# A change to a kernel

A Trainium2 kernel in Tile. Each change is traced through the code before it is run; then its result is given, and at the end why.

## The inputs

From the reference program:

~~~python
kernel_name = 'mk_adj_resnorm_d4_adj_256_2de995'
~~~

The reference program's inputs, by name, type and shape:

~~~text
x: float32 [3327, 256]
adj: int32 [3327, 3327]
L0_gnn_W_src_w: float32 [256, 256]
L0_gnn_W_src_b: float32 [256]
L0_gnn_W_tgt_w: float32 [256, 256]
L0_gnn_W_tgt_b: float32 [256]
L0_gnn_a_w: float32 [256]
L1_gnn_W: float32 [256, 256]
L1_gnn_a: float32 [512]
L2_gnn_W_fc: float32 [256, 256]
L2_gnn_b_fc: float32 [256]
L2_gnn_w_att: float32 [512]
L2_gnn_b_att: float32 []
L3_gnn_t: float32 []
L3_gnn_W1: float32 [4, 256, 64]
L3_gnn_a1: float32 [4, 128]
L3_gnn_W2: float32 [4, 256, 64]
L3_gnn_a2: float32 [4, 128]
~~~

## The kernel

This version passes the check below. Parts that the changes do not touch are left out, as marked.

~~~python
from contextlib import ExitStack
import concourse.bass as bass
import concourse.tile as tile
from concourse import mybir
from concourse.masks import make_identity
from concourse._compat import with_exitstack
F32 = mybir.dt.float32
BF16 = mybir.dt.bfloat16
I32 = mybir.dt.int32
U32 = mybir.dt.uint32
U16 = mybir.dt.uint16
AF = mybir.ActivationFunctionType
ALU = mybir.AluOpType
AX = mybir.AxisListType
PSUM = bass.MemoryType.PSUM
DRAM = bass.MemoryType.DRAM
P = 128
BANK = 512
SLOPE = 0.2
EPS = 1e-5
BIG = 1e30
KMAX = 56
CHUNK = 64
FIRST = 3
SETS = (5, 9, 12)
LEVELS = {
    5: (56, 38, 34, 32, 28),
    9: (56, 40, 37, 35, 33, 32, 30, 29, 27),
    12: (56, 41, 38, 36, 35, 34, 33, 31, 30, 29, 27, 26),
}
FAR = 1e6
ROW = 260
OWN = 772
# ... lines 34 to 57 left out
):
    nc = tc.nc
    n, dim = x.shape
    nt = -(-n // P)
    kc = dim // P
    heads = l3_w1.shape[0]
    hd = l3_w1.shape[2]
    assert dim == kc * P and heads * hd == dim
    def rows_of(it):
        return min(P, n - it * P)
    ctx.enter_context(nc.allow_non_contiguous_dma(reason="biases as columns, weights by heads"))
    const = ctx.enter_context(tc.tile_pool(name="const", bufs=1))
    nodes = ctx.enter_context(tc.tile_pool(name="nodes", bufs=1))
    small = ctx.enter_context(tc.tile_pool(name="small", bufs=4))
    dram = ctx.enter_context(tc.tile_pool(name="dram", bufs=1, space=DRAM))
    ident = const.tile([P, P], F32, name="ident")
    make_identity(nc, ident)
    minus_half = const.tile([P, 1], F32, name="minus_half")
    nc.vector.memset(minus_half, -0.5)
    h = [nodes.tile([P, dim], F32, name=f"h{it}") for it in range(nt)]
    at_d = dram.tile([nt * P, n], BF16, name="at_d")
    table_d = dram.tile([nt * P, ROW], F32, name="table_d")
    def copy_rows(engine, dst, src):
        rows = dst.shape[0]
        whole = rows // 16 * 16
        for lo, hi in ((0, whole), (whole, rows)):
            if lo < hi:
                engine.dma_start(dst[lo:hi], src[lo:hi])
    def load_weight(work, src, extra, name):
        t = work.tile([P, kc, dim + extra], F32, tag="weight", name=name)
        nc.sync.dma_start(t[:, :, :dim], src.rearrange("(c p) f -> p c f", p=P))
        return t
    def load_row(work, src, name):
        size = src.shape[0]
        t = work.tile([P, size], F32, tag="row_" + name, name=name, bufs=1)
        nc.sync.dma_start(
            t, bass.AP(tensor=src.tensor, offset=src.offset, ap=[[0, P], [1, size]])
        )
        return t
    def load_column(const, src, name):
        t = const.tile([P, kc], F32, name=name)
        nc.sync.dma_start(t, src.rearrange("(c p) -> p c", p=P))
        return t
    def dots(work, dst, weight, row, nh):
        for c in range(kc):
            t = work.tile([P, dim], F32, tag="spread", name="dots", bufs=4)
            nc.vector.tensor_mul(t, weight[:, c, :dim], row)
            nc.vector.tensor_reduce(
                dst[:, c, :], t.rearrange("p (h d) -> p h d", h=nh), axis=AX.X, op=ALU.add
            )
    def attend(it, prob, proj, pool, psum, acc, col, width, copies):
        pn = rows_of(it)
        for g, j0 in enumerate(range(0, nt, 4)):
            js = range(j0, min(j0 + 4, nt))
            ptp = psum.tile([P, 4, P], F32, tag="tp", name="ptp")
            pt = pool.tile([P, 4, P], F32, tag="pt", name="pt", bufs=3)
# ... lines 114 to 128 left out
            for j in js:
                w = rows_of(j)
                nc.tensor.matmul(
# ... lines 132 to 134 left out
                    start=(j == 0),
                    stop=(j == nt - 1),
                )
            yield
    def norm(dst, y, pn):
        stats = small.tile([P, nc.vector.BN_STATS_DIM], F32, tag="stats", name="stats")
        nc.vector.bn_stats(stats[:pn], y)
        mv = small.tile([P, nc.vector.BN_AGGR_DIM], F32, tag="mv", name="mv")
        nc.vector.bn_aggr(mv[:pn], stats[:pn])
        rstd = small.tile([P, 1], F32, tag="rstd", name="rstd")
        nc.vector.tensor_scalar(rstd[:pn], mv[:pn, 1:2], EPS, None, op0=ALU.add)
        nc.gpsimd.tensor_tensor(rstd[:pn], rstd[:pn], minus_half[:pn], op=ALU.pow)
        nc.vector.tensor_scalar(
            dst, y, mv[:pn, 0:1], rstd[:pn], op0=ALU.subtract, op1=ALU.mult
        )
    def residual_norm(work, dst, acc, total, skip, pn):
        inv = small.tile([P, 1], F32, tag="inv", name="inv")
        nc.vector.reciprocal(inv[:pn], total[:pn])
        y = work.tile([P, dim], F32, tag="spread", name="y")
        nc.vector.scalar_tensor_tensor(
            y[:pn], acc, inv[:pn], skip, op0=ALU.mult, op1=ALU.add
        )
        norm(dst, y[:pn], pn)
    sizes = [nt // 4 + (b < nt % 4) for b in range(4)]
    firsts = [sum(sizes[:b]) for b in range(4)]
    blocks = [list(range(f, f + s)) for f, s in zip(firsts, sizes)]
    wide = max(sizes) * P
    assert nt % 2 == 0
    halves = [(0, nt // 2 * P), (nt // 2 * P, n)]
    wider = max(max(SETS), nt // 2) * P
    def cols_of(block):
        return block[0] * P, min(n, (block[-1] + 1) * P)
    def norms(block, ys):
        mv = small.tile([P, len(block), 2], F32, tag="mvs", name="mvs")
        if rows_of(block[-1]) < P:
            nc.vector.memset(mv, 1.0)
        for s, it in enumerate(block):
            pn = rows_of(it)
            stats = small.tile([P, nc.vector.BN_STATS_DIM], F32, tag="stats", name="stats")
            nc.vector.bn_stats(stats[:pn], ys[s][:pn])
            nc.vector.bn_aggr(mv[:pn, s, :], stats[:pn])
            if s == len(block) // 2:
                yield
        yield from scaled(block, ys, mv)
    def scaled(block, ys, mv):
        rstd = small.tile([P, len(block)], F32, tag="rstds", name="rstds")
        nc.vector.tensor_scalar(rstd, mv[:, :, 1], EPS, None, op0=ALU.add)
        nc.gpsimd.tensor_tensor(
            rstd, rstd, minus_half.to_broadcast([P, len(block)]), op=ALU.pow
        )
        yield
        for s, it in enumerate(block):
            pn = rows_of(it)
            nc.vector.tensor_scalar(
                h[it][:pn], ys[s][:pn], mv[:pn, s, 0:1], rstd[:pn, s : s + 1],
                op0=ALU.subtract, op1=ALU.mult,
            )
            if s == len(block) // 2:
                yield
        yield
    def sparse0(lost):
        GROUP, TURNS, LEAD = 8, 11, 4
        starts = [sum(SETS[:s]) for s in range(len(SETS))]
        with ExitStack() as s0:
            const0 = s0.enter_context(tc.tile_pool(name="s_const", bufs=1))
            io0 = s0.enter_context(tc.tile_pool(name="s_io", bufs=2))
            gath = s0.enter_context(tc.tile_pool(name="gath", bufs=1))
            ps0 = s0.enter_context(tc.tile_pool(name="s_ps", bufs=2, space=PSUM))
            assert max(SETS) * P <= 3 * BANK
            s0.enter_context(
                tc.manual_schedule(
# ... lines 206 to 211 left out
            w_tgt = const0.tile([P, kc, dim + 1], F32, name="w_tgt0")
# ... lines 213 to 215 left out
            w_src = const0.tile([P, kc, dim], F32, name="w_src0")
            nc.scalar.dma_start(w_src, w_src_t.rearrange("(c p) f -> p c f", p=P))
            bs_row = load_row(const0, b_src, "bs_row")
            for c in range(kc):
                t = io0.tile([P, dim], F32, tag="hs", name="dots0")
                nc.vector.tensor_mul(t, w_tgt[:, c, :dim], a_row)
                nc.vector.tensor_reduce(w_tgt[:, c, dim : dim + 1], t, axis=AX.X, op=ALU.add)
            nc.vector.tensor_scalar_mul(
                w_tgt[:, :, dim], w_tgt[:, :, dim], SLOPE / (1.0 - SLOPE)
            )
            ones = const0.tile([P, P], F32, name="ones")
            nc.vector.memset(ones, 1.0)
            off_diag = const0.tile([P, P], F32, name="off_diag")
            nc.vector.tensor_scalar(off_diag, ident, -1.0, 1.0, op0=ALU.mult, op1=ALU.add)
            rev = const0.tile([P, nt * P], U16, name="rev")
            for lo, hi in halves:
                hi = -(-hi // P) * P
                rev_i = io0.tile([P, nt * P // 2], I32, tag="adj_i", name="rev_i")
                nc.gpsimd.iota(
                    rev_i[:, : hi - lo], pattern=[[-1, hi - lo]], base=n - lo,
                    channel_multiplier=0,
                )
                nc.vector.tensor_copy(rev[:, lo:hi], rev_i[:, : hi - lo])
            own_i = const0.tile([P, nt], U32, name="own_i")
            for s, size in enumerate(SETS):
                nc.gpsimd.iota(
                    own_i[:, starts[s] : starts[s] + size], pattern=[[P, size]], base=0,
                    channel_multiplier=1,
                )
            own_f = const0.tile([P, nt], F32, name="own_f")
# ... lines 246 to 248 left out
            for s, size in enumerate(SETS):
                lo, hi = starts[s] * P, min(n, (starts[s] + size) * P)
                own_d.append(dram.tile([size * P, OWN], F32, name=f"own{s}_d"))
                copy_rows(nc.gpsimd, own_d[s][: hi - lo, dim : 2 * dim], x[lo:hi, :])
            def own_rows(it):
                s = max(s for s in range(len(SETS)) if starts[s] <= it)
                at0 = (it - starts[s]) * P
                return own_d[s][at0 : at0 + P, :]
            def columns_of(it):
                pn = rows_of(it)
                xt = io0.tile([P, kc, P], F32, tag="xt", name="xt", bufs=4)
                nc.sync.dma_start(xt[:, :, :pn], x_t_p[:, :, it * P : it * P + pn])
                return xt, pn
            def project(p, xt, pn, weight):
                for k in range(kc):
                    nc.tensor.matmul(
                        p[:pn, : weight.shape[2]], xt[:, k, :pn], weight[:, k, :],
                        start=(k == 0), stop=(k == kc - 1),
                    )
            def targets(it):
                xt, pn = columns_of(it)
                row = io0.tile([P, ROW], F32, tag="row", name="row", bufs=3)
                nc.vector.memset(row[:, dim:], 0.0)
                if pn < P:
                    nc.vector.memset(row[:, :dim], 0.0)
                    nc.vector.memset(row[:, dim : dim + 1], -FAR)
                pt = ps0.tile([P, BANK], F32, tag="acc", name="pt")
                project(pt, xt, pn, w_tgt)
                yield
                nc.vector.tensor_add(row[:pn, :dim], pt[:pn, :dim], bt_row[:pn])
                nc.scalar.copy(row[:pn, dim : dim + 1], pt[:pn, dim : dim + 1])
                nc.scalar.dma_start(table_d[it * P : (it + 1) * P, :], row)
                nc.scalar.dma_start(own_rows(it)[:, 2 * dim :], row)
                yield
            def sources(it):
                xt, pn = columns_of(it)
                pss = ps0.tile([P, BANK], F32, tag="ps", name="pss", bufs=1)
                project(pss, xt, pn, w_src)
                yield
                minus = io0.tile([P, dim], F32, tag="minus", name="minus")
                if pn < P:
                    nc.vector.memset(minus, 0.0)
                    nc.scalar.dma_start(own_rows(it)[pn:, dim : 2 * dim], minus[pn:])
                nc.vector.scalar_tensor_tensor(
                    minus[:pn], pss[:pn, :dim], -1.0, bs_row[:pn],
                    op0=ALU.mult, op1=ALU.subtract,
                )
                nc.scalar.dma_start(own_rows(it)[:, :dim], minus)
                yield
            lists_d = [
                dram.tile([size * P, KMAX + 2], U32, name=f"lists{s}_d")
                for s, size in enumerate(SETS)
            ]
            sums_d = [
                dram.tile([size * P, dim], F32, name=f"sums{s}_d") for s, size in enumerate(SETS)
            ]
            len_c = nt * P // CHUNK
            def neighbours(s):
                size = SETS[s]
                keys = io0.tile([P, max(SETS)], F32, tag="keys", name="keys")
                ranks = io0.tile([P, max(SETS)], F32, tag="ranks", name="ranks")
                ranks_i = io0.tile([P, max(SETS)], U32, tag="ranks_i", name="ranks_i")
                key_rows = ps0.tile([P, max(SETS) * P], F32, tag="keys", name="key_rows", bufs=1)
                payloads = []
                of_rows = iter(())
                for t in range(size):
# ... lines 315 to 317 left out
                    cand = io0.tile([P, len_c, 8], F32, tag="cand", name="cand")
                    sums = io0.tile([P, 4], F32, tag="sums", name="sums")
                    if pn < P:
                        nc.vector.memset(sums, 0.0)
                    for b, (lo, hi) in enumerate(halves):
                        w, padded = hi - lo, -(-(hi - lo) // P) * P
                        adj_i = io0.tile([P, nt * P // 2], I32, tag="adj_i", name="adj_i")
                        copy_rows(nc.sync, adj_i[:pn, :w], adj[it * P : it * P + pn, lo:hi])
                        v = io0.tile([P, wider], U16, tag="num", name="num")
# ... lines 327 to 330 left out
                        nc.vector.scalar_tensor_tensor(
                            v[:pn, :w], adj_i[:pn, :w], 0.0, rev[:pn, lo:hi],
                            op0=ALU.not_equal, op1=ALU.mult, accum_out=sums[:pn, b : b + 1],
                        )
                        if lo <= it * P < hi:
                            at0 = it * P - lo
                            own_v = v[:, at0 : at0 + P]
                            junk = io0.tile([P, P], F32, tag="junk", name="junk")
                            nc.vector.scalar_tensor_tensor(
                                junk, own_v, -1.0, ident, op0=ALU.mult, op1=ALU.mult,
                                accum_out=sums[:, 2:3],
                            )
                            nc.vector.tensor_mul(own_v, own_v, off_diag)
                        chunks = padded // CHUNK
                        for c in range(chunks):
                            if c == chunks // 2:
                                next(of_rows if b else before, None)
                                yield
                            nc.vector.max(
                                cand[:, lo // CHUNK + c, :], v[:, c * CHUNK : (c + 1) * CHUNK]
                            )
                        yield
                    few = io0.tile([P, FIRST * len_c + 8], F32, tag="few", name="few")
                    nc.vector.tensor_copy(
                        few[:, : FIRST * len_c].rearrange("p (c f) -> p c f", f=FIRST),
                        cand[:, :, :FIRST],
                    )
                    nc.vector.max(few[:, FIRST * len_c :], cand[:, :, FIRST:])
                    found = io0.tile([P, KMAX], F32, tag="found", name="found")
                    for r in range(0, KMAX, 8):
                        nc.vector.max(found[:, r : r + 8], few)
                        if r + 8 < KMAX:
                            nc.vector.match_replace(
                                out=few, in_to_replace=found[:, r : r + 8], in_values=few,
                                imm_value=0.0,
                            )
                    yield
                    nc.vector.tensor_reduce(
                        sums[:, 3:4], found, axis=AX.X, op=ALU.add, negate=True
                    )
                    nc.vector.tensor_reduce(lost[:, it : it + 1], sums, axis=AX.X, op=ALU.add)
                    payload = io0.tile([P, KMAX + 2], U32, tag=f"pay{t}", name="payload", bufs=1)
                    nc.vector.tensor_scalar(
                        payload[:, :KMAX], found, -1.0, float(n), op0=ALU.mult, op1=ALU.add
                    )
                    nc.vector.tensor_copy(payload[:, KMAX : KMAX + 1], own_i[:, it : it + 1])
                    nc.vector.tensor_scalar_mul(
                        payload[:, KMAX + 1 :], sums[:, 2:3], -1.0
                    )
                    payloads.append(payload)
                    junk = io0.tile([P, P], F32, tag="junk", name="junk")
                    count = io0.tile([P, 1], F32, tag="count", name="count")
                    nc.vector.tensor_scalar(
                        junk[:, :KMAX], found, 0.0, 0.0, op0=ALU.is_gt, op1=ALU.add,
                        accum_out=count,
                    )
                    nc.vector.scalar_tensor_tensor(
                        keys[:, t : t + 1], count, 4096.0, own_f[:, it : it + 1],
                        op0=ALU.mult, op1=ALU.subtract,
                    )
                    key_diag = io0.tile([P, P], F32, tag="key_diag", name="key_diag")
                    nc.vector.tensor_scalar_mul(key_diag, ident, keys[:, t : t + 1])
                    nc.tensor.matmul(
                        key_rows[:, t * P : (t + 1) * P], ones, key_diag, start=True, stop=True
                    )
                    yield
# ... lines 397 to 399 left out
                for t in range(size):
                    junk = io0.tile([P, wider], U16, tag="num", name="junk2")
                    nc.vector.tensor_scalar(
                        junk[:, : size * P], key_rows[:, : size * P], keys[:, t : t + 1], 0.0,
                        op0=ALU.is_gt, op1=ALU.add, accum_out=ranks[:, t : t + 1],
                    )
                nc.vector.tensor_copy(ranks_i[:, :size], ranks[:, :size])
# ... lines 407 to 410 left out
            def write_list(s, t):
                ranks_i, payloads = placed[s]
                nc.gpsimd.indirect_dma_start(
                    out=lists_d[s][:, :],
                    out_offset=bass.IndirectOffsetOnAxis(ap=ranks_i[:, t : t + 1], axis=0),
                    in_=payloads[t][:, :], in_offset=None,
                )
            def read_lists(s):
                lst = io0.tile([P, max(SETS), KMAX + 2], U32, tag="lst", name="lst")
                nc.gpsimd.dma_start(
                    lst[:, : SETS[s], :], lists_d[s].rearrange("(t p) k -> p t k", p=P)
                )
                listed[s] = lst
            tiles = [(s, t) for s, size in enumerate(SETS) for t in range(size)]
            places = {key: LEVELS[SETS[key[0]]][key[1]] for key in tiles}
# ... lines 426 to 431 left out
            def gather(q):
                (s, t), k0, k1 = parts[q]
                if k0 == 0:
                    entry = held[s, t] = {"g": []}
                    lst = listed[s][:, t, :]
                    own = io0.tile([P, OWN], F32, tag="own", name="own_of", bufs=4)
                    nc.gpsimd.indirect_dma_start(
                        out=own[:, :], out_offset=None, in_=own_d[s][:, :],
                        in_offset=bass.IndirectOffsetOnAxis(ap=lst[:, KMAX : KMAX + 1], axis=0),
                    )
                    entry["lst"], entry["own"] = lst, own
                entry = held[s, t]
                g = gath.tile([P, GROUP, ROW], F32, tag=f"g{q % TURNS}", name="g")
                for k in range(k0, k1):
                    nc.gpsimd.indirect_dma_start(
                        out=g[:, k - k0, :], out_offset=None, in_=table_d[:, :],
                        in_offset=bass.IndirectOffsetOnAxis(
                            ap=entry["lst"][:, k : k + 1], axis=0
                        ),
                    )
                    if k % 2 and between:
                        between.pop(0)()
                entry["g"].append(g)
            def lay_out(q):
                (s, t), _, _ = parts[q]
                entry = held[s, t]
                both = entry["both"] = ps0.tile([P, 2, dim], F32, tag="both", name="both")
                nc.scalar.copy(both[:, 0, :], entry["own"][:, :dim])
                nc.scalar.copy(both[:, 1, :], a_row)
            def largest(y, rows, minus_src, m):
                nc.vector.tensor_tensor(
                    y, rows, minus_src[:, None, :].to_broadcast([P, m, dim]), op=ALU.max
                )
            def weighted(y, sc, a):
                nc.vector.scalar_tensor_tensor(
                    y, y, 1.0, a, op0=ALU.mult, op1=ALU.mult, accum_out=sc
                )
            shares = []
            def add_shares():
                while shares:
                    shares.pop(0)()
            def score(q):
                (s, t), k0, k1 = parts[q]
                entry = held[s, t]
                own, g, kt = entry["own"], entry["g"][k0 // GROUP], places[s, t]
                minus_src, a = entry["both"][:, 0, :], entry["both"][:, 1, :]
                y_own = None
                if k0 == 0:
                    sc = entry["sc"] = io0.tile([P, KMAX + 1], F32, tag="sc", name="sc", bufs=3)
                    if kt < KMAX:
                        at = nt + starts[s] + t
                        nc.vector.tensor_scalar(
                            lost[:, at : at + 1], entry["lst"][:, kt : kt + 1], float(n), None,
                            op0=ALU.is_lt,
                        )
                    y_own = io0.tile([P, 1, dim], F32, tag="y_own", name="y_own", bufs=1)
                    largest(y_own, own[:, None, 2 * dim : 3 * dim], minus_src, 1)
                    pen = io0.tile([P, 1], F32, tag="pen", name="pen")
                    nc.vector.tensor_scalar(
                        pen, entry["lst"][:, KMAX + 1 : KMAX + 2], 0.0, -FAR,
                        op0=ALU.is_equal, op1=ALU.mult,
                    )
                sc = entry["sc"]
                ys = []
                for lo in range(k0, k1, 4):
                    m = min(4, k1 - lo)
                    y = io0.tile([P, 4, dim], F32, tag="y0", name="y0")
# ... lines 499 to 503 left out
                if k0 == 0:
                    weighted(y_own[:, 0, :], sc[:, kt : kt + 1], a)
                    shares.append(
                        lambda: nc.vector.scalar_tensor_tensor(
                            sc[:, kt : kt + 1], sc[:, kt : kt + 1], pen,
                            own[:, 3 * dim : 3 * dim + 1], op0=ALU.add, op1=ALU.add,
                        )
                    )
# ... lines 512 to 518 left out
            def combine(s, t):
                add_shares()
                entry = held[s, t]
                kt, sc = places[s, t], entry["sc"]
                top = io0.tile([P, 1], F32, tag="top", name="top")
                nc.vector.tensor_reduce(top, sc[:, : kt + 1], axis=AX.X, op=ALU.max)
                nc.vector.tensor_scalar_mul(top, top, SLOPE - 1.0)
                total = entry["total"] = io0.tile([P, 1], F32, tag="total", name="total")
                w = io0.tile([P, KMAX + 1], F32, tag="w0", name="w0")
                nc.scalar.activation(
                    w[:, : kt + 1], sc[:, : kt + 1], AF.Exp, bias=top, scale=1.0 - SLOPE,
                    accum_out=total,
                )
                acc = entry["acc"] = ps0.tile([P, 2, dim], F32, tag="acc", name="acc0")
                own_row = entry["own"][:, 2 * dim : 3 * dim]
                def scale(rows, k):
                    nc.scalar.activation(rows, rows, AF.Copy, scale=w[:, k : k + 1])
                def add_up(dst, rows, start, stop):
                    nc.tensor.matmul(dst, ident, rows, start=start, stop=stop)
                scale(own_row, kt)
                singles = [own_row]
                groups = [(g, k0, min(GROUP, kt - k0)) for g, k0 in
                          zip(entry["g"], range(0, kt, GROUP))]
                left = kt // 2
                for g, k0, m in groups[-1:] + groups[:-1]:
                    for k in range(m):
# ... lines 545 to 547 left out
                    for k in reversed(range(0, m - 1, 2)):
                        left -= 1
                        add_up(acc, g[:, k : k + 2, :dim], left == kt // 2 - 1, left == 0)
                        while singles:
                            add_up(acc[:, len(singles) - 1, :], singles.pop(), False, False)
            def add_input(s, t):
                entry = held[s, t]
                inv = io0.tile([P, 1], F32, tag="inv0", name="inv0")
                nc.vector.reciprocal(inv, entry["total"])
                y = entry["y"] = io0.tile([P, dim], F32, tag="hs", name="hs")
                nc.vector.scalar_tensor_tensor(
                    y, entry["acc"][:, 0, :], inv, entry["own"][:, dim : 2 * dim],
                    op0=ALU.mult, op1=ALU.add,
                )
                nc.vector.scalar_tensor_tensor(
                    y, entry["acc"][:, 1, :], inv, y, op0=ALU.mult, op1=ALU.add
                )
            def put_back(s, t):
                entry = held.pop((s, t))
                nc.gpsimd.indirect_dma_start(
                    out=sums_d[s][:, :],
                    out_offset=bass.IndirectOffsetOnAxis(
                        ap=entry["lst"][:, KMAX : KMAX + 1], axis=0
                    ),
                    in_=entry["y"][:, :], in_offset=None,
                )
            def take(s):
                for t in range(SETS[s]):
                    it = starts[s] + t
                    pn = rows_of(it)
                    copy_rows(nc.scalar, h[it][:pn], sums_d[s][t * P : t * P + pn, :])
            moments = {}
            def finish_sums(s):
                block = range(starts[s], starts[s] + SETS[s])
                mv = small.tile([P, max(SETS), 2], F32, tag="mv0", name="mv0", bufs=2)
                if rows_of(block[-1]) < P:
                    nc.vector.memset(mv, 1.0)
                for k, it in enumerate(block):
                    pn = rows_of(it)
                    stats = small.tile([P, nc.vector.BN_STATS_DIM], F32, tag="stats", name="stats")
                    nc.vector.bn_stats(stats[:pn], h[it][:pn])
                    nc.vector.bn_aggr(mv[:pn, k, :], stats[:pn])
                rstd = small.tile([P, max(SETS)], F32, tag="rstd0", name="rstd0", bufs=2)
                size = SETS[s]
                nc.vector.tensor_scalar(rstd[:, :size], mv[:, :size, 1], EPS, None, op0=ALU.add)
                moments[s] = mv, rstd
            def finish_root(s):
                rstd = moments[s][1][:, : SETS[s]]
                nc.gpsimd.tensor_tensor(
                    rstd, rstd, minus_half.to_broadcast([P, SETS[s]]), op=ALU.pow
                )
            def finish(s):
                mv, rstd = moments.pop(s)
                for k in range(SETS[s]):
                    it = starts[s] + k
                    pn = rows_of(it)
                    nc.vector.tensor_scalar(
                        h[it][:pn], h[it][:pn], mv[:pn, k, 0:1], rstd[:pn, k : k + 1],
                        op0=ALU.subtract, op1=ALU.mult,
                    )
            first = neighbours(0)
            for it in range(nt):
                for _ in targets(it):
                    pass
                next(first, None)
            for _ in first:
                pass
# ... lines 615 to 621 left out
            def at_step(q, what, *args):
                due.setdefault(q, []).append(lambda: what(*args))
            for q, (key, k0, _) in enumerate(parts):
                if k0 == 0:
                    at_step(max(q - 2, 0), lay_out, q)
            for q, key in ends.items():
                at_step(q + 4, add_input, *key)
# ... lines 629 to 638 left out
            for s in range(1, len(SETS)):
                at = begins[s] - LEAD - 1
                at_step(at, read_lists, s)
                at -= SETS[s] // 4 + 1
                for it in range(SETS[s]):
                    at_step(at, between.append, lambda s=s, it=it: write_list(s, it))
                ahead.append(neighbours(s))
                steps += 6 * SETS[s] + 3
                owed[at] = steps
            for q in range(LEAD):
                gather(q)
            done = 0
            for q in range(len(parts)):
                left = [(d, c) for d, c in owed.items() if d >= q]
                goal = max((-(-(c - done) // (d - q + 1)) for d, c in left), default=0)
                for _ in range(goal):
                    while next(ahead[0], ahead) is ahead:
# ... lines 656 to 664 left out
            for q in sorted(due):
                for what in due[q]:
                    what()
                while between:
                    between.pop(0)()
            assert not between
    def dense0():
        with ExitStack() as l0:
            work = l0.enter_context(tc.tile_pool(name="work0", bufs=2))
            proj0 = l0.enter_context(tc.tile_pool(name="proj0", bufs=1))
            proj = proj0.tile([P, nt, dim], F32, name="proj")
            const0 = l0.enter_context(tc.tile_pool(name="const0", bufs=1))
            big0 = l0.enter_context(tc.tile_pool(name="big0", bufs=1))
            io0 = l0.enter_context(tc.tile_pool(name="io0", bufs=2))
            relus = l0.enter_context(tc.tile_pool(name="relus", bufs=8))
            ps_sc = l0.enter_context(tc.tile_pool(name="ps_sc", bufs=2, space=PSUM))
            ps0 = l0.enter_context(tc.tile_pool(name="ps0", bufs=1, space=PSUM))
# ... lines 682 to 687 left out
            G = 32
            window = const0.tile([P, kc, 2 * G - 1], F32, name="window")
            nc.vector.memset(window, 0.0)
            nc.vector.tensor_copy(window[:, :, G - 1], a_col)
            qa = const0.tile([P, kc], F32, name="qa")
            nc.vector.tensor_scalar_mul(qa, a_col, SLOPE / (1.0 - SLOPE))
            qa_wide = const0.tile([P, kc, BANK], F32, name="qa_wide")
            nc.vector.tensor_copy(qa_wide, qa[:, :, None].to_broadcast([P, kc, BANK]))
            tgt_t = big0.tile([P, kc, n], F32, name="tgt_t")
            x_t_p = x_t.rearrange("(c p) n -> p c n", p=P)
            for j0 in range(0, n, BANK):
                jw = min(BANK, n - j0)
                xt = relus.tile([P, kc, BANK], F32, tag="relu", name="xt")
                nc.sync.dma_start(xt[:, :, :jw], x_t_p[:, :, j0 : j0 + jw])
                for c in range(kc):
                    pg = ps_sc.tile([P, BANK], F32, tag="sc", name="pg")
# ... lines 704 to 714 left out
                for i0 in range(0, jw, P):
                    iw = min(P, jw - i0)
                    pg = ps_sc.tile([P, BANK], F32, tag="sc", name="pr")
# ... lines 718 to 730 left out
            cuts = [min(n, BANK * (banks * s // n_pass)) for s in range(n_pass + 1)]
            widest = max(b - a for a, b in zip(cuts, cuts[1:]))
            width_sc = BANK * -(-widest // BANK)
            def finish0(it, z):
                pn = rows_of(it)
                xr = io0.tile([P, dim], F32, tag="xr", name="xr")
                copy_rows(nc.sync, xr[:pn], x[it * P : it * P + pn, :])
                top = small.tile([P, 1], F32, tag="top", name="top")
                nc.vector.tensor_reduce(top[:pn], z[:pn], axis=AX.X, op=ALU.max, negate=True)
                total = small.tile([P, 1], F32, tag="total", name="total")
                nc.scalar.activation(z[:pn], z[:pn], AF.Exp, bias=top[:pn], accum_out=total[:pn])
                yield
                acc = ps0.tile([P, dim], F32, tag="acc", name="acc0")
                yield from attend(it, z, proj, io0, ps0, acc[:pn], 0, dim, "vs")
                residual_norm(work, h[it][:pn], acc[:pn], total, xr[:pn], pn)
            pending = iter(())
            turn = 0
            for it in range(nt):
                pn = rows_of(it)
                xt = io0.tile([P, kc, P], F32, tag="xti", name="xti")
                nc.sync.dma_start(xt[:, :, :pn], x_t_p[:, :, it * P : it * P + pn])
                src = io0.tile([P, kc, P], F32, tag="src", name="src")
                if pn < P:
                    nc.vector.memset(src, 0.0)
                for c in range(kc):
                    pg = ps0.tile([P, BANK], F32, tag="tp", name="pgs")
# ... lines 757 to 767 left out
                z = io0.tile([P, n], F32, tag="z0", name="z0")
                for lo, hi in zip(cuts, cuts[1:]):
                    width = hi - lo
                    adj_i = io0.tile([P, widest], I32, tag="adj", name="adj_i")
                    copy_rows(nc.sync, adj_i[:pn, :width], adj[it * P : it * P + pn, lo:hi])
                    mask = io0.tile([P, widest], BF16, tag="mask", name="mask")
                    nc.vector.tensor_scalar(
                        mask[:pn, :width], adj_i[:pn, :width], 0, -BIG,
                        op0=ALU.is_equal, op1=ALU.mult,
                    )
                    sc = ps_sc.tile([P, width_sc], F32, tag="sc", name="sc")
                    spans = [(b, min(b + BANK, width)) for b in range(0, width, BANK)]
                    for b0, b1 in spans:
                        for c in range(kc):
                            nc.tensor.matmul(
                                sc[:, b0:b1], qa_wide[:, c, :P], tgt_t[:, c, lo + b0 : lo + b1],
                                start=(c == 0), stop=False, skip_group_check=True,
                            )
                        for c in range(kc):
                            nc.tensor.matmul(
                                sc[:, b0:b1], src[:, c, :], qa_wide[:, c, : b1 - b0],
                                start=False, stop=False, skip_group_check=True,
                            )
                    for q in range(G):
                        groups = [g for g in range(P // G) if g * G + q < pn]
                        for c in range(kc):
                            rs = []
                            for g in groups:
                                i = g * G + q
                                r = relus.tile([P, widest], F32, tag="relu", name="relu")
# ... lines 798 to 802 left out
                                else:
                                    nc.vector.tensor_scalar(
                                        r[:, :width], tgt_t[:, c, lo:hi],
                                        src[:, c, i : i + 1], 0.0, op0=ALU.add, op1=ALU.max,
                                    )
                                turn += 1
                                rs.append(r)
                            for b0, b1 in spans:
                                for g, r in zip(groups, rs):
                                    nc.tensor.matmul(
# ... lines 813 to 816 left out
                                        stop=(c == kc - 1 and q == G - 1),
                                        skip_group_check=True,
                                    )
                        next(pending, None)
                    nc.vector.scalar_tensor_tensor(
                        z[:pn, lo:hi], sc[:pn, :width], 1.0 - SLOPE, mask[:pn, :width],
                        op0=ALU.mult, op1=ALU.add,
                    )
                for _ in pending:
# ... lines 826 to 829 left out
    def layers(rs):
        work = rs.enter_context(tc.tile_pool(name="work", bufs=2))
        feats = rs.enter_context(tc.tile_pool(name="feats", bufs=1))
        rates = rs.enter_context(tc.tile_pool(name="rates", bufs=1))
        edges = rs.enter_context(tc.tile_pool(name="edges", bufs=3))
        turn_p = rs.enter_context(tc.tile_pool(name="turn_p", bufs=1))
        ps = rs.enter_context(tc.tile_pool(name="ps", bufs=1, space=PSUM))
        spare = [0]
        def bank(i):
            return ps.tile([P, BANK], F32, tag=f"b{i}", name=f"acc{i}")
        def misc(banks):
            spare[0] += 1
            i = banks[spare[0] % len(banks)]
            return ps.tile([P, BANK], F32, tag=f"b{i}", name="misc")
        class Layer:
            def __init__(self, name, slot, nh, leaky, load, bias=None):
                self.slot, self.nh, self.leaky, self.bias = slot, nh, leaky, bias
                self.weight = work.tile([P, kc, dim + nh], F32, tag="weight", name=name + "w")
                row_src, row_dst = load(self.weight)
                dots(work, self.weight[:, :, dim : dim + nh], self.weight, row_dst, nh)
                if leaky:
                    self.w_src = work.tile([P, kc, nh], F32, tag="w_src", name="w_src")
                    dots(work, self.w_src, self.weight, row_src, nh)
                    self.rate_d = dram.tile([heads, n], F32, name=f"rate_{slot}{nh}_d")
                self.feat = [None] * nt
                self.rate = [None] * len(blocks)
            def project(self, j, ht, banks):
                pn = rows_of(j)
                nh, width = self.nh, dim // self.nh
                pacc = misc(banks)
                for k in range(kc):
                    nc.tensor.matmul(
                        pacc[:pn, : dim + nh], ht[:, k, :pn], self.weight[:, k, :],
                        start=(k == 0), stop=(k == kc - 1),
                    )
                last = pacc[:pn, dim : dim + nh]
                if self.leaky:
                    f = feats.tile([P, dim + 2 * heads], F32, tag=f"{self.slot}{j}", name="feat")
                    nc.scalar.activation(f[:pn, dim : dim + nh], last, AF.Exp)
                    nc.scalar.activation(
                        f[:pn, dim + nh : dim + 2 * nh], last, AF.Exp, scale=SLOPE - 1.0
                    )
                    for lo in range(0, dim, width):
                        nc.scalar.activation(
                            f[:pn, lo : lo + width], pacc[:pn, lo : lo + width], AF.Copy,
                            scale=f[:pn, dim + lo // width : dim + lo // width + 1],
                        )
                else:
                    f = feats.tile([P, 3, dim + 2], BF16, tag=f"{self.slot}{j}", name="feat3")
                    v = work.tile([P, dim + 1], F32, tag="v", name="v")
                    nc.vector.tensor_add(v[:pn, :dim], pacc[:pn, :dim], self.bias[:pn])
                    nc.scalar.activation(v[:pn, dim : dim + 1], last, AF.Exp)
                    nc.vector.tensor_scalar_mul(v[:pn, :dim], v[:pn, :dim], v[:pn, dim : dim + 1])
                    for s in range(3):
                        nc.scalar.copy(f[:pn, s, : dim + 1], v[:pn])
                        if s < 2:
                            nc.vector.tensor_sub(v[:pn], v[:pn], f[:pn, s, : dim + 1])
                self.feat[j] = f
            def rates_of(self, b, ht, banks):
                c0, c1 = cols_of(blocks[b])
                for lo in range(0, c1 - c0, BANK):
# ... lines 891 to 897 left out
                    row = work.tile([heads, BANK], F32, tag="spread", name="rate_row", bufs=4)
                    nc.scalar.activation(
                        row[: self.nh, : hi - lo], pr[: self.nh, : hi - lo], AF.Exp,
                        scale=1.0 - SLOPE,
                    )
                    nc.sync.dma_start(
                        self.rate_d[: self.nh, c0 + lo : c0 + hi], row[: self.nh, : hi - lo]
                    )
                rate = rates.tile(
# ... lines 907 to 913 left out
            def weigh(self, j, b, at, h_of):
                pn = rows_of(j)
                c0, c1 = cols_of(blocks[b])
                q = self.feat[j][:pn, dim + self.nh + h_of : dim + self.nh + h_of + 1]
                e = edges.tile([P, wide], F32, tag="e", name="e", bufs=8)
                nc.vector.scalar_tensor_tensor(
                    e[:pn, : c1 - c0], self.rate[b][:pn, h_of, : c1 - c0], q,
                    at[:pn, : c1 - c0], op0=ALU.max, op1=ALU.mult,
                )
                return e
        def adjacent(j, b, first=False):
# ... lines 925 to 927 left out
            at = edges.tile([P, wide], BF16, tag="at", name="at")
# ... lines 929 to 931 left out
            at_i = edges.tile([P, wide], I32, tag="e", name="at_i", bufs=8)
# ... lines 933 to 936 left out
        def turn(b, banks):
            ht = turn_p.tile([P, kc, wide], F32, tag="ht", name="ht")
            for it in blocks[b]:
# ... lines 940 to 950 left out
                yield ht, it
        def prepare(nxt, b, banks, normed=True):
            if not normed:
                yield from norms(blocks[b], [h[it] for it in blocks[b]])
            for ht, it in turn(b, banks):
                at0 = (it - blocks[b][0]) * P
                yield
                nxt.project(it, ht[:, :, at0 : at0 + P], banks)
                yield
            if nxt.leaky:
                nxt.rates_of(b, ht, banks)
                yield
        LATER = 4
        pending = []
        def work_off(steps=1):
            while steps and pending:
                if next(pending[0], pending) is pending:
                    pending.pop(0)
                else:
                    steps -= 1
        def work_until(done):
            while not done():
                assert pending
                work_off()
        def one_head(layer, nxt, banks_next):
            for b, block in enumerate(blocks):
# ... lines 977 to 999 left out
                for s, it in enumerate(block):
                    pn = rows_of(it)
                    inv = small.tile([P, 1], F32, tag="inv", name="inv")
# ... lines 1003 to 1008 left out
        def many_heads(layer, nxt, finish):
            pairs = layer.nh // 2
            for b, block in enumerate(blocks):
# ... lines 1012 to 1042 left out
                o = turn_p.tile([P, pairs, wide], F32, tag="ht", name="o")
                sums = edges.tile([P, wide], F32, tag="e", name="sums", bufs=8)
# ... lines 1045 to 1050 left out
        def staged(units, stages):
            last = max(at for _, at in units) + max(lag for lag, _ in stages)
            for step in range(last + 1):
                for lag, what in reversed(stages):
                    for unit, at in units:
                        if at + lag == step:
                            what(unit)
                yield
        def inverses(block, sums, inv):
            full = [s for s, it in enumerate(block) if rows_of(it) == P]
            turned = misc((6, 7))
# ... lines 1062 to 1074 left out
        def below(dst, v):
            nc.scalar.activation(dst, v, AF.Relu, scale=-1.0)
            nc.scalar.activation(dst, dst, AF.Exp, scale=-1.0)
        def finish_hidden(b, o, sums):
            block = blocks[b]
            inv = small.tile([P, max(sizes) * heads], F32, tag="invs", name="invs", bufs=2)
            yield from inverses(block, sums, inv)
            held = {}
            def cols(u):
                return u[0] * P, min((u[-1] + 1) * P, cols_of(block)[1] - cols_of(block)[0])
            def spread(u):
# ... lines 1086 to 1099 left out
                t = held[u[0]] = work.tile(
# ... lines 1101 to 1103 left out
            def scale(u):
                lo, hi = cols(u)
                v, t = o[:, :, lo:hi], held[u[0]][:, :, : hi - lo]
                nc.vector.tensor_tensor(v, v, t, op=ALU.mult)
                below(t, v)
            def elu(u):
                lo, hi = cols(u)
                v, t = o[:, :, lo:hi], held.pop(u[0])[:, :, : hi - lo]
                nc.vector.scalar_tensor_tensor(v, t, -1.0, v, op0=ALU.add, op1=ALU.max)
            def project(u):
                for s in u:
                    l3b.project(block[s], o[:, :, s * P : (s + 1) * P], (6, 7))
# ... lines 1116 to 1121 left out
        def finish_last(b, o, sums):
            block = blocks[b]
            inv = small.tile([P, max(sizes) * heads], F32, tag="invs", name="invs", bufs=2)
            yield from inverses(block, sums, inv)
            mv = small.tile([P, len(block), 2], F32, tag="mvs", name="mvs")
# ... lines 1127 to 1129 left out
            def back(s):
# ... lines 1131 to 1137 left out
                both = work.tile([P, 2, 2 * P], F32, tag="spread", name="both", bufs=4)
# ... lines 1139 to 1153 left out
            def add(s):
                it = block[s]
                pn = rows_of(it)
                v, t = held.pop(s)
                nc.vector.scalar_tensor_tensor(
                    v[:pn], t[:pn], -1.0, v[:pn], op0=ALU.add, op1=ALU.max
                )
                nc.vector.tensor_add(h[it][:pn], v[:pn], h[it][:pn])
                stats = small.tile([P, nc.vector.BN_STATS_DIM], F32, tag="stats", name="stats")
                nc.vector.bn_stats(stats[:pn], h[it][:pn])
                nc.vector.bn_aggr(mv[:pn, s, :], stats[:pn])
# ... lines 1165 to 1170 left out
        heads_at = turn_p.tile([P, heads], F32, name="heads_at")
# ... lines 1172 to 1174 left out
        def load_plain(w, row_src, row_dst):
            def load(t):
                nc.sync.dma_start(t[:, :, :dim], w.rearrange("(c p) f -> p c f", p=P))
                return load_row(work, row_src, "src"), load_row(work, row_dst, "dst")
            return load
        def load_heads(w, a):
            def load(t):
# ... lines 1182 to 1187 left out
                for s, name in enumerate(("src", "dst")):
                    r = work.tile([P, dim], F32, tag="row_" + name, name=name, bufs=1)
# ... lines 1190 to 1221 left out
    lost = nodes.tile([P, 2 * nt], F32, name="lost")
# ... lines 1223 to 1226 left out
    with ExitStack() as fs:
        ps_f = fs.enter_context(tc.tile_pool(name="ps_f", bufs=1, space=PSUM))
        most = small.tile([P, 2], F32, tag="most", name="most")
# ... lines 1230 to 1232 left out
        marks = ps_f.tile([1, 1], F32, name="marks")
        nc.tensor.matmul(marks, most[:, 0:1], most[:, 1:2], start=True, stop=True)
        marks_i = small.tile([1, 1], I32, tag="marks", name="marks_i")
# ... lines 1236 to 1241 left out
def build(arrays):
    import concourse.bacc as bacc
    nc = bacc.Bacc("TRN2", target_bir_lowering=False, num_devices=1)
    args = [
        nc.dram_tensor(name, a.shape, mybir.dt.from_np(a.dtype), kind="ExternalInput").ap()
        for name, a in arrays.items()
    ]
    args.append(
        nc.dram_tensor("out_0_dram", arrays["in_x_dram"].shape, F32, kind="ExternalOutput").ap()
# ... lines 1251 to 1256 left out
    def put(name, turn=lambda a: a):
        return np.ascontiguousarray(turn(np.asarray(inputs[name])))
    def turned(a):
        return a.T
# ... lines 1261 to 1281 left out
def kernel(**inputs):
    from concourse.bass_utils import run_bass_kernel_spmd
    arrays = laid_out(inputs)
    nc = build(arrays)
    r = run_bass_kernel_spmd(nc, [arrays], core_ids=[0])
    return r.results[0]["out_0_dram"]
~~~

## The check

Each version is built for the chip and then run in the instruction-level simulator with its race detector on. The run must end, and the outputs must be finite and agree with the reference within bounds. A version can fail by a data race, a semaphore race, a deadlock, NaN or inf, wrong values, a read of memory that it has not written, or a refusal by the build. The simulator fills memory that was never written with NaN and refuses most reads of bytes that still belong to an earlier tile. Tile gives a tile its slot at its first write; tiles of one tag take their slots in the order in which the code first writes them, while other ready work may be reordered; a deadlock over slots is found when the kernel is built.

## Change 1, to the kernel above

~~~diff
--- before.py
+++ after.py
@@ -20,8 +20,9 @@
 EPS = 1e-5
 BIG = 1e30
 KMAX = 56
-CHUNK = 64
+CHUNK = 104
 FIRST = 3
+BASE = 4096
 SETS = (5, 9, 12)
 LEVELS = {
     5: (56, 38, 34, 32, 28),
@@ -76,7 +77,8 @@
     nc.vector.memset(minus_half, -0.5)
     h = [nodes.tile([P, dim], F32, name=f"h{it}") for it in range(nt)]
     at_d = dram.tile([nt * P, n], BF16, name="at_d")
-    table_d = dram.tile([nt * P, ROW], F32, name="table_d")
+    assert n <= BASE
+    table_d = dram.tile([n + 1, ROW], F32, name="table_d")
     def copy_rows(engine, dst, src):
         rows = dst.shape[0]
         whole = rows // 16 * 16
@@ -232,7 +234,7 @@
                 hi = -(-hi // P) * P
                 rev_i = io0.tile([P, nt * P // 2], I32, tag="adj_i", name="rev_i")
                 nc.gpsimd.iota(
-                    rev_i[:, : hi - lo], pattern=[[-1, hi - lo]], base=n - lo,
+                    rev_i[:, : hi - lo], pattern=[[1, hi - lo]], base=BASE + lo,
                     channel_multiplier=0,
                 )
                 nc.vector.tensor_copy(rev[:, lo:hi], rev_i[:, : hi - lo])
@@ -271,13 +273,12 @@
                 nc.vector.memset(row[:, dim:], 0.0)
                 if pn < P:
                     nc.vector.memset(row[:, :dim], 0.0)
-                    nc.vector.memset(row[:, dim : dim + 1], -FAR)
                 pt = ps0.tile([P, BANK], F32, tag="acc", name="pt")
                 project(pt, xt, pn, w_tgt)
                 yield
                 nc.vector.tensor_add(row[:pn, :dim], pt[:pn, :dim], bt_row[:pn])
                 nc.scalar.copy(row[:pn, dim : dim + 1], pt[:pn, dim : dim + 1])
-                nc.scalar.dma_start(table_d[it * P : (it + 1) * P, :], row)
+                nc.scalar.dma_start(table_d[1 + it * P : 1 + it * P + pn, :], row[:pn])
                 nc.scalar.dma_start(own_rows(it)[:, 2 * dim :], row)
                 yield
             def sources(it):
@@ -303,6 +304,7 @@
                 dram.tile([size * P, dim], F32, name=f"sums{s}_d") for s, size in enumerate(SETS)
             ]
             len_c = nt * P // CHUNK
+            assert all((-(-hi // P) * P - lo) % CHUNK == 0 for lo, hi in halves)
             def neighbours(s):
                 size = SETS[s]
                 keys = io0.tile([P, max(SETS)], F32, tag="keys", name="keys")
@@ -350,12 +352,18 @@
                                 cand[:, lo // CHUNK + c, :], v[:, c * CHUNK : (c + 1) * CHUNK]
                             )
                         yield
-                    few = io0.tile([P, FIRST * len_c + 8], F32, tag="few", name="few")
+                    few = io0.tile([P, FIRST * len_c + 9], F32, tag="few", name="few")
                     nc.vector.tensor_copy(
                         few[:, : FIRST * len_c].rearrange("p (c f) -> p c f", f=FIRST),
                         cand[:, :, :FIRST],
                     )
-                    nc.vector.max(few[:, FIRST * len_c :], cand[:, :, FIRST:])
+                    nc.vector.max(few[:, FIRST * len_c : FIRST * len_c + 8], cand[:, :, FIRST:])
+                    nc.vector.tensor_reduce(
+                        sums[:, 3:4], few[:, : FIRST * len_c + 8], axis=AX.X, op=ALU.add, negate=True
+                    )
+                    lack = few[:, FIRST * len_c + 8 :]
+                    nc.vector.tensor_reduce(lack, sums, axis=AX.X, op=ALU.add)
+                    nc.vector.tensor_scalar_min(lack, lack, float(BASE + n - 1))
                     found = io0.tile([P, KMAX], F32, tag="found", name="found")
                     for r in range(0, KMAX, 8):
                         nc.vector.max(found[:, r : r + 8], few)
@@ -371,7 +379,7 @@
                     nc.vector.tensor_reduce(lost[:, it : it + 1], sums, axis=AX.X, op=ALU.add)
                     payload = io0.tile([P, KMAX + 2], U32, tag=f"pay{t}", name="payload", bufs=1)
                     nc.vector.tensor_scalar(
-                        payload[:, :KMAX], found, -1.0, float(n), op0=ALU.mult, op1=ALU.add
+                        payload[:, :KMAX], found, 1.0 - BASE, 0.0, op0=ALU.add, op1=ALU.max
                     )
                     nc.vector.tensor_copy(payload[:, KMAX : KMAX + 1], own_i[:, it : it + 1])
                     nc.vector.tensor_scalar_mul(
@@ -481,8 +489,8 @@
                     if kt < KMAX:
                         at = nt + starts[s] + t
                         nc.vector.tensor_scalar(
-                            lost[:, at : at + 1], entry["lst"][:, kt : kt + 1], float(n), None,
-                            op0=ALU.is_lt,
+                            lost[:, at : at + 1], entry["lst"][:, kt : kt + 1], 0.0, None,
+                            op0=ALU.is_gt,
                         )
                     y_own = io0.tile([P, 1, dim], F32, tag="y_own", name="y_own", bufs=1)
                     largest(y_own, own[:, None, 2 * dim : 3 * dim], minus_src, 1)
@@ -605,6 +613,10 @@
                         h[it][:pn], h[it][:pn], mv[:pn, k, 0:1], rstd[:pn, k : k + 1],
                         op0=ALU.subtract, op1=ALU.mult,
                     )
+            none = io0.tile([1, ROW], F32, tag="pen", name="none")
+            nc.vector.memset(none, 0.0)
+            nc.vector.memset(none[:, dim : dim + 1], -FAR)
+            nc.scalar.dma_start(table_d[0:1, :], none)
             first = neighbours(0)
             for it in range(nt):
                 for _ in targets(it):
~~~

### Trace

1. The hunks in order.
- Constants: `CHUNK` 64 to 104, new `BASE = 4096`.
- `table_d`: from `nt * P` to `n + 1` rows, with an assert `n <= BASE`.
- `rev`: iota now rises from `BASE + lo`.
- `targets`: the -FAR memset for padding is removed, and the table store moves to rows `1 + it * P` onward with `row[:pn]`.
- New assert that the padded halves divide by `CHUNK`.
- `few`: one column wider, with `lack` computed through `sums[:, 3:4]`, two reduces and a min.
- `payload`: `found + (1 - BASE)` clamped at 0.
- `lost` level test: `is_lt n` becomes `is_gt 0`.
- New tile `none`, io0 tag "pen", stored to `table_d[0:1]`.

2. Sizes. `SETS` sums to 26, so nt is 26. `OWN` 772 and `ROW` 260 give dim 256. The halves are (0, 1664) and (1664, n), and n lies in 3201..3328. The old list used index n as its empty row in a table of 3328 rows, so the passing code needs n < 3328. The assert on `BASE` therefore holds. The padded halves are 1664 = 16·104 each, so the second assert holds.

3. Does chunk indexing still fit `cand`? `len_c` = 3328 // 104 = 32. Half 0 writes slots 0..15. Half 1 has `lo // CHUNK` = 16 and writes 16..31. The first chunk reads v[0:104], a middle one v[832:936], the last v[1560:1664]. All 32 slots are written. `chunks // 2` = 8 still gives one yield inside each half, so a tile still yields 2+2+1+1 = 6 times, which agrees with `6 * SETS[s] + 3`.

4. Does `rev` hold the values? The largest is 4096+3327 = 7423, below 65535 and exact in fp32. `rev_i` is 1664 wide and both halves fill it exactly. The columns of v from w to padded depend on lines 327-330, left out; the diff leaves their job unchanged, because `scalar_tensor_tensor` still writes only `:w`.

5. `few` is 96+9 = 105 columns. The copy writes 0..95, `max` writes 96..103, `lack` is column 104. The reduce with negate reads 0..103, all written. Are all four columns of `sums` written before `lack` reads them? Columns 0 and 1 come from the two halves, column 2 from the half holding the diagonal, column 3 from the line just above. For a short tile the memset covers partitions from pn. All are written. The later write of column 3 with `-found` follows the read of it in `lack` on VectorE, a dependency within tracked tiles.

6. What does `lack` hold? All edges, less the self edge, less those kept: the sum of the missed values. With none missed it is 0. With one missed it is that value, at most BASE+n-1, and the min leaves it alone. With two or more the sum is at least 8193, while BASE+n-1 is at most 8191, so the clamp cuts it and the final `lost` stays positive.
Sums for about 60 neighbours stay near 450,000, exact in fp32. Could a wrong list give `lost` 0? Only if the found values cancel the missing sum, and the clamp prevents that for multiple misses. A degree above 56 also leaves a positive remainder.

7. Does the wider chunk lose more rows? Each chunk keeps 8, of which 3 are sure, then the best 8 of the rest, then `lack`. LEVELS put typical degrees near 32, about one per chunk, so an excess above nine is rare. A row that still loses something marks `lost`, which feeds `marks`; the branch on it is in omitted lines. The mark itself is still positive.

8. Sort order. The lists now run from the largest j down, with zeros last. `match_replace` on distinct positives zeroes one at a time, and replacing 0 with 0 is harmless. Later sums change only in order.

9. Payload: found = 4096+j gives j+1; found = 0 gives max(-4095, 0) = 0. First neighbour j=0 reads row 1, last j=n-1 reads row n, empty reads row 0. The table has rows 0..n. Writes: tile 0 to 1..128, tile 12 to 1537..1664, tile 25 to 3201..n. Row 0 comes from `none`. There is no overlap, no gap, and every index is in range. The level test `lst[kt] > 0` means a neighbour beyond kt; it is the old test in the new code.

10. Who writes row 0 before a gather? `none` gets memset 0 over 260 columns, then -FAR at 256, then its DMA on the scalar queue. Queue order is not completion, as the Trainium skill's DMA page says about two DMAs through one engine. The gathers name `table_d[:, :]`, though, so Tile's tracked dependency on that DRAM tile covers this store along with the 26 tile stores.
The vector memsets wait on nothing of the gathers, so the scalar DMA can always issue. The next tile of tag "pen" is first written in `score`, and its slot release follows that DMA, which closes the deadlock question here.

11. Padding rows after the removed memset. `row` partitions from pn now hold 0 in column 256, and reach only `own_d`. In `score`, `pen` is -FAR because `sums[:, 2]` is 0 there, so the own score is near -FAR; the 0 in column 3·dim adds nothing. All other scores come from row 0 at -FAR too. The max is finite and some exponent is 1, so `total` is positive. `take` reads only `:pn` of `sums_d`. The memsets still write all of `row` before the full store to `own_rows`.

12. Self edges: `-sums[:, 2]` is now 4096+j when present, and `pen` tests only equality with 0. The U32 column holds it.

13. Space. "pen" grows from 32 to 1056 bytes per slot, two slots: +2048. `cand` goes 1664 to 1024, two slots: -1280. `few` goes 672 to 448: -448. Net +320 bytes per partition.
The larger known tiles are gath 91,520; h 26,624; adj_i 13,312; own 12,352; y0 8,192; rev 6,656; num 6,656; lst 5,568; xt 4,096; w_tgt and w_src about 4,100; row, payloads and rows of bias about 9,300. With the rest, the total comes near 206,000 of about 212,992. Some tiles are left out, so the total cannot be formed; the margin is not proved.

14. Legality. `lack` operations are fp32 SBUF on VectorE. `none` is [1, 260], and a tag with mixed partition counts already appears in "spread" ([heads, BANK] beside [P, dim]). `tensor_scalar_min` is not named in the Trainium skill; it sits beside the used `tensor_scalar_mul`, and no printed line contradicts it. `adj_i` and PSUM shapes are untouched.

15. Weighing. No fault is found. The riskiest new access is the gather of row 0, closed by `nc.scalar.dma_start(table_d[0:1, :], none)` with the tracked dependency on `table_d`. The remaining doubts are the 320 extra bytes and the builder's min helper. The forecast is that the version passes.

Verdict before the run: it passes the check (chance of passing: 85 in 100).

### Result

The version passed the check.

## Why change 1 passed

A near version produced NaN or inf:

~~~text
NonfiniteError: table_d_100 has 260 nan elements, 0.78125% of the runs that the gather moves
~~~

From that version to this one:

~~~diff
--- before.py
+++ after.py
@@ -79,5 +79,5 @@
     at_d = dram.tile([nt * P, n], BF16, name="at_d")
     assert n <= BASE
-    table_d = dram.tile([2 * BASE, ROW], F32, name="table_d")
+    table_d = dram.tile([n + 1, ROW], F32, name="table_d")
     def copy_rows(engine, dst, src):
         rows = dst.shape[0]
@@ -279,5 +279,5 @@
                 nc.vector.tensor_add(row[:pn, :dim], pt[:pn, :dim], bt_row[:pn])
                 nc.scalar.copy(row[:pn, dim : dim + 1], pt[:pn, dim : dim + 1])
-                nc.scalar.dma_start(table_d[BASE + it * P : BASE + it * P + pn, :], row[:pn])
+                nc.scalar.dma_start(table_d[1 + it * P : 1 + it * P + pn, :], row[:pn])
                 nc.scalar.dma_start(own_rows(it)[:, 2 * dim :], row)
                 yield
@@ -364,5 +364,5 @@
                     lack = few[:, FIRST * len_c + 8 :]
                     nc.vector.tensor_reduce(lack, sums, axis=AX.X, op=ALU.add)
-                    nc.vector.tensor_scalar_min(lack, lack, 2.0 * BASE - 1.0)
+                    nc.vector.tensor_scalar_min(lack, lack, float(BASE + n - 1))
                     found = io0.tile([P, KMAX], F32, tag="found", name="found")
                     for r in range(0, KMAX, 8):
@@ -379,5 +379,7 @@
                     nc.vector.tensor_reduce(lost[:, it : it + 1], sums, axis=AX.X, op=ALU.add)
                     payload = io0.tile([P, KMAX + 2], U32, tag=f"pay{t}", name="payload", bufs=1)
-                    nc.vector.tensor_copy(payload[:, :KMAX], found)
+                    nc.vector.tensor_scalar(
+                        payload[:, :KMAX], found, 1.0 - BASE, 0.0, op0=ALU.add, op1=ALU.max
+                    )
                     nc.vector.tensor_copy(payload[:, KMAX : KMAX + 1], own_i[:, it : it + 1])
                     nc.vector.tensor_scalar_mul(
~~~

The easiest place to break is `lack`, a sum that becomes a gather index. With nothing missed it is 0 and reads row 0, which `none` fills. With one value missed it is that neighbour's own `BASE + j`. With two or more it is at least 4096 + 4097 = 8193, no neighbour's number, and the clamp must turn it into some row that was written.

`float(BASE + n - 1)` does that: `found` plus `1.0 - BASE` gives n, the last row that `targets` stores in a table of `n + 1` rows. The row of results is wrong there, but the sum of `found` stays below the sum of all edges but the self edge, so `lost` stays positive and marks it.

The near version clamped to `2.0 * BASE - 1.0` = 8191 and used `found` unchanged as index. Its stores covered row 0 and rows 4096 to 4096 + n - 1, at most 7423 for n up to 3328. Row 8191 existed but was never written.

The message fits: 260 elements are one `ROW`, and 0.78125% is one run of 128, likely one partition with a clamped `lack`. The message does not name the index. The deciding rule comes from the code and the message: every index that the clamp can produce must be a written row.

On a chip. No chip run of this version is shown, and a pass in the simulator leaves that open.

The trace in hindsight. The forecast was right. Step 6 with step 9 decided it: the clamp ends at BASE+n-1, and index n is written. Step 6 credits the clamp only with keeping `lost` positive; that it also picks a written row was left unsaid.

Step 8, "distinct positives", is false in the clamped case: `lack` = BASE+n-1 can equal a kept neighbour n-1; that row is marked by `lost`.

Step 7's "rare" was a guess; the near run likely shows a row that missed two or more. Step 11's zero padding rows rested on left-out lines, as did the branch on the marks; step 13's total was partly a guess, and its 12,352 for `own` leaves out the padding that the step counts for "pen" (4 slots of 3,104 make 12,416). The pass settles that the build accepts the size and `tensor_scalar_min`.

To carry over. When a sum or clamped value enters a list of gather indices, map the clamp's bound through the index formula and check that a store writes exactly that row, not only that the row lies inside the table.
